# A change to a kernel

A Trainium2 kernel in raw Bass. Each change is traced through the code before it is run; then its result is given, and at the end why.

## The inputs

From the reference program:

~~~python
kernel_name = 'mk_adj_ffn_d1_adj_r2_77c9ef'
~~~

The reference program's inputs, by name, type and shape:

~~~text
x: float32 [10000, 128]
adj: float32 [10000, 10000]
L0_gnn_item_feat: float32 [10000, 128]
L0_gnn_W_item: float32 [128, 128]
L0_gnn_b_item: float32 [128]
L0_gnn_W_user: float32 [128, 128]
L0_gnn_b_user: float32 [128]
L0_ffn_W_gat: float32 [128, 16]
L0_ffn_att_src: float32 [4, 4]
L0_ffn_att_dst: float32 [4, 4]
L0_ffn_b_gat: float32 [16]
L0_ffn_ln_gamma: float32 [16]
L0_ffn_ln_beta: float32 [16]
L0_ffn_W1: float32 [4, 128, 256]
L0_ffn_b1: float32 [4, 256]
L0_ffn_W2: float32 [4, 256, 128]
L0_ffn_b2: float32 [4, 128]
L0_ffn_edge_index: int32 [2, 524288]
~~~

## The kernel

This version passes the check below. Parts that the changes do not touch are left out, as marked.

~~~python
from contextlib import ExitStack
import concourse.bass as bass
from concourse import mybir
ALU = mybir.AluOpType
ACT = mybir.ActivationFunctionType
F32 = mybir.dt.float32
BF16 = mybir.dt.bfloat16
I32 = mybir.dt.int32
AX_X = mybir.AxisListType.X
P = 128
SRC_BITS = 14
LO_BITS = 7
BIG = float(2.0 ** 100)
# ... lines 14 to 17 left out
def center(v, link, agg, bias, squares, col, blocks):
    _, _, width = agg.shape
    link(v.tensor_tensor(agg, agg, bias[:, :].unsqueeze(1).broadcast_to([P, blocks, width]), ALU.add))
# ... lines 21 to 45 left out
            link(v.tensor_tensor(cmpb[:, :, 0:j], sj.broadcast_to([P, blocks, j]), score[:, :, 0:j], ALU.is_gt))
            link(v.tensor_tensor(order[:, :, 0:j], order[:, :, 0:j], cmpb[:, :, 0:j], ALU.add))
    link(v.tensor_reduce(col[:, 0, :], score[:, :, :], AX_X, ALU.max))
    return v.tensor_tensor(cmpb[:, :, :], score[:, :, :],
                           col[:, 0, :].unsqueeze(2).broadcast_to([P, blocks, exp]), ALU.subtract)
def share_gates(v, link, order, gexp, col, gate, blocks):
    exp = order.shape[2]
    link(v.scalar_tensor_tensor(out=gexp[:, :, :], in0=order[:, :, :], scalar=1.5, in1=gexp[:, :, :],
                                op0=ALU.is_lt, op1=ALU.mult))
    link(v.tensor_reduce(col[:, 1, :], gexp[:, :, :], AX_X, ALU.add))
    link(v.reciprocal(col[:, 5, :], col[:, 1, :]))
    return v.tensor_tensor(gate, gexp[:, :, :], col[:, 5, :].unsqueeze(2).broadcast_to([P, blocks, exp]), ALU.mult)
def adj_ffn_kernel(nc, x, adj, item_feat, W_item, b_item, W_user, b_user, W_gat, att_src, att_dst, b_gat,
                   ln_gamma, ln_beta, W1, b1, W2, b2, edge_index, out):
    N, D = x.shape
    NI = item_feat.shape[0]
    E = edge_index.shape[1]
    HEADS, EXP = att_src.shape
    HE = HEADS * EXP
    FF = W1.shape[2]
    ROW = HE + 2 * HEADS
    BATCH = 512
    NB = -(-N // BATCH)
    GR = BATCH // 32
    LAST_ROWS = N - (NB - 1) * BATCH
    LAST_COLS = -(-LAST_ROWS // 32) * 32
# ... lines 72 to 78 stand in the diff
    LW = max(LOADS) * 32
    CHUNKS = LOADS
    assert sum(CHUNKS) == KT
    COFF = [sum(CHUNKS[:c]) for c in range(len(CHUNKS))]
    NCH = len(CHUNKS)
    PER = NCH // NLD
# ... lines 85 to 91 stand in the diff
    VC = 2 * VH
    UC = 480
    NBLK = NB * BATCH // P
    TPB = 6
    CAP = TPB * P
    HG = 8
    PARTS = 3
    TRI = 3
    NTRI = BATCH // P * TPB // TRI
    ROWS_AS = NTRI * PARTS * HEADS
    TINY = float(2.0 ** -126)
    OUT_OF_LIST = 131072
    EMPTY = 200 << SRC_BITS
    HIST_FROM = 11
    HIST_N = 22
    NSIDE = 3
    SIDE_LAG = 2
    HIST_LAST = VC // HG - (NB - 1 - HIST_FROM) * HIST_N
    BASE_AFTER = 6
    PAIRS = NBLK // 2
    SHARE = 4096
    MOST = 2000
    ROUND = float(3 * 2 ** 22)
    assert NBLK % 2 == 0 and MOST + UC < SHARE and MOST > CAP
    assert VC % (2 * HG) == 0 and HIST_N % 2 == 0 and HIST_LAST > 0
    lists = nc.dram_tensor("edge_lists", [NBLK * CAP, 1], I32).ap()
    lanes_dram = nc.dram_tensor("edge_lanes", [NBLK, CAP], BF16).ap()
    with ExitStack() as ctx:
# ... lines 120 to 126 left out
        iota_lane = sb("iota_lane", [P, P], BF16)
        lane_col = sb("lane_col", [P, 1])
        iota_blk = sb("iota_blk", [P, NBLK])
        part_sel = sb("part_sel", [ROWS_AS, NTRI, HEADS, P], BF16)
        onesb = sb("onesb", [PARTS, P], BF16)
        clamp_count = sb("clamp_count", [P, NBLK])
        left_count = sb("left_count", [P, 1], I32)
        source = sb("source", [P, NBLK * TPB], I32)
        pass_one = ctx.enter_context(ExitStack())
        def hsb(name, shape, dt=F32):
            return pass_one.enter_context(nc.sbuf_tensor(name, shape, dt))
        slot = hsb("slot", [P, UC], I32)
        pay = hsb("pay", [P, UC], I32)
        w_userT = hsb("w_userT", [P, P])
        w_rows = hsb("w_rows", [P, ROW])
        bias_user = hsb("bias_user", [P, 1])
        h_items = hsb("h_items", [P, KT, D])
        h_rest = hsb("h_rest", [RES, D])
        prep = ctx.enter_context(ExitStack())
        def psb(name, shape, dt=F32):
            return prep.enter_context(nc.sbuf_tensor(name, shape, dt))
        def psem(name):
            return prep.enter_context(nc.semaphore(name))
        edge_x = psb("edge_x", [P, HC], I32)
        edge_y = psb("edge_y", [P, HC], I32)
        bufA = psb("bufA", [P, HC], I32)
# ... lines 153 to 160 stand in the diff
        side_lane = psb("side_lane", [P, NSIDE, HG, P], BF16)
# ... lines 162 to 168 stand in the diff
        both = psb("both", [P, PAIRS])
        hist_ps = prep.enter_context(nc.psum_tensor("hist_ps", [NBLK, P], F32))
        base_ps = prep.enter_context(nc.psum_tensor("base_ps", [P, NBLK], F32))
        s_ld = psem("edges_loaded")
        s_free = psem("edge_buffers_free")
        s_ldy = psem("second_destinations_loaded")
        s_ldx = psem("second_sources_loaded")
        s_const = psem("constants_ready")
        s_prep = psem("prep_step")
        s_hot = psem("onehots_ready")
        s_side = psem("lane_sides_ready")
        s_cum = psem("running_counts_read")
        s_step = psem("counts_parted")
        s_clamp = psem("counts_turned")
        s_hist = psem("onehots_used")
        s_z = psem("histogram_cleared")
        s_tot = psem("totals_ready")
        s_base = psem("bases_ready")
        s_left = psem("leftover_ready")
        s_leftp = psem("leftover_summed")
        s_slot = psem("slots_ready")
        e_halves = edge_index.rearrange("a (p h c) -> a h p c", p=P, h=2)
        def prep_steps(dve, v):
            n = [0]
            def step(ins, width=0):
                n[0] += 1
                ins.then_inc(s_prep, 1)
                yield 0.1 + width / 960.0
                dve.wait_ge(s_prep, n[0])
            def compact(key, shift, length, spare, marks, kept):
                for bit in compact_stages(length):
                    nxt = 2 * bit
                    last = nxt >= length
                    m = min(length - bit, kept) if last else length - bit
                    yield from step(v.tensor_scalar(marks[:, bit:bit + m], shift[:, bit:bit + m], bit, None,
                                                    ALU.bitwise_and), m / 2)
                    if not last:
                        yield from step(v.scalar_tensor_tensor(out=spare[:, nxt:length], in0=marks[:, nxt:length],
                                                               scalar=0.0, in1=shift[:, nxt:length],
                                                               op0=ALU.is_equal, op1=ALU.mult), length - nxt)
                        if length - bit > nxt:
                            yield from step(v.copy_predicated(spare[:, nxt:length - bit], marks[:, nxt + bit:length],
                                                              shift[:, nxt + bit:length]), length - nxt - bit)
                    yield from step(v.copy_predicated(key[:, 0:m], marks[:, bit:bit + m], key[:, bit:bit + m]), m)
                    spare, shift = shift, spare
            invalid, holes = bufA[:, :].bitcast(F32), bufB[:, :].bitcast(F32)
            for h, (code, src) in enumerate(((edge_x, edge_y), (edge_y, edge_x))):
# ... lines 216 to 219 left out
                yield from step(v.tensor_scalar(invalid, code[:, :], float(N), None, ALU.is_ge), HC / 2)
                yield from step(v.tensor_tensor_scan(holes, invalid, invalid, 0.0, ALU.add, ALU.max), HC)
                yield from step(v.scalar_tensor_tensor(out=bufC[:, :], in0=invalid, scalar=0.0, in1=holes,
                                                       op0=ALU.is_equal, op1=ALU.mult), HC)
                yield from step(v.tensor_scalar(nval[:, h:h + 1], holes[:, HC - 1:HC], -1.0, float(HC),
                                                ALU.mult, ALU.add))
                yield from step(v.tensor_scalar(code[:, :], code[:, :], SRC_BITS, None, ALU.logical_shift_left), HC / 2)
                if h == 1:
                    dve.wait_ge(s_ldx, 16)
                yield from step(v.tensor_scalar(src[:, :], src[:, :], float(N - 1), None, ALU.min), HC / 2)
                yield from step(v.tensor_tensor(code[:, :], code[:, :], src[:, :], ALU.bitwise_or), HC)
                if h == 0:
                    v.nop().then_inc(s_free, 1)
                yield from compact(code[:, :], bufC[:, :], HC, bufB[:, :], bufA[:, :], VH)
                yield from step(v.tensor_copy(valid[:, h * VH:(h + 1) * VH], code[:, 0:VH]), VH / 2)
                if h == 0:
                    v.nop().then_inc(s_free, 1)
            dve.wait_ge(s_const, 1)
            dst_i, work, live_i, clamped_i, loose_i = (t[:, 0:VC] for t in (bufA, bufB, bufC, edge_x, edge_y))
            live, clamped, loose = live_i.bitcast(F32), clamped_i.bitcast(F32), loose_i.bitcast(F32)
            for h in range(2):
                yield from step(v.tensor_scalar(live[:, h * VH:(h + 1) * VH], iota_col[:, :], nval[:, h:h + 1], None,
                                                ALU.is_lt), VH / 2)
            yield from step(v.tensor_scalar(work, valid[:, :], (1 << SRC_BITS) - 1, None, ALU.bitwise_and), VC / 2)
            yield from step(v.scalar_tensor_tensor(out=clamped, in0=work, scalar=float(N - 1), in1=live,
                                                   op0=ALU.is_ge, op1=ALU.mult), VC)
            yield from step(v.scalar_tensor_tensor(out=loose, in0=work, scalar=float(N - 1), in1=live,
                                                   op0=ALU.is_lt, op1=ALU.mult), VC)
# ... lines 248 to 272 stand in the diff
            yield from step(v.tensor_scalar(c[6], c[6], float(NBLK - 1), None, ALU.min), UC / 2)
            yield from step(v.tensor_scalar(live2, iota_col[:, 0:UC], nval[:, 2:3], None, ALU.is_lt), UC / 2)
            yield from step(v.scalar_tensor_tensor(out=blk_of, in0=live2, scalar=float(P), in1=c[6],
                                                   op0=ALU.mult, op1=ALU.add), UC)
            yield from step(v.tensor_scalar(keep, blk_of, float(P + PAIRS), None, ALU.is_ge), UC / 2)
            yield from step(v.scalar_tensor_tensor(out=pair_of, in0=keep, scalar=float(-PAIRS), in1=blk_of,
                                                   op0=ALU.mult, op1=ALU.add), UC)
            yield from step(v.tensor_scalar(share, keep, 1.0 / SHARE - 1.0, 1.0, ALU.mult, ALU.add), UC / 2)
            yield from step(v.memset(rank, 0.0), UC / 2)
            first, second = tot[:, 0:PAIRS], tot[:, PAIRS:NBLK]
            for b in range(PAIRS):
                yield from step(v.scalar_tensor_tensor(out=same, in0=pair_of, scalar=iota_blk[:, b:b + 1], in1=share,
                                                       op0=ALU.is_equal, op1=ALU.mult,
                                                       accum_out=both[:, b:b + 1]), UC)
            yield from step(v.tensor_scalar(first, both[:, :], ROUND, None, ALU.add))
            yield from step(v.tensor_scalar(first, first, -ROUND, None, ALU.add))
            yield from step(v.tensor_tensor(second, both[:, :], first, ALU.subtract))
            yield from step(v.tensor_scalar(second, second, float(SHARE), None, ALU.mult))
            v.nop().then_inc(s_tot, 1)
            yield "bases"
            dve.wait_ge(s_base, 1)
            yield from step(v.tensor_scalar(base[:, :], base_ps[:, :], float(MOST), None, ALU.min))
            yield from step(v.scalar_tensor_tensor(out=both[:, :], in0=base[:, PAIRS:NBLK], scalar=1.0 / SHARE,
                                                   in1=base[:, 0:PAIRS], op0=ALU.mult, op1=ALU.add))
            for b in range(PAIRS):
                yield from step(v.scalar_tensor_tensor(out=same, in0=pair_of, scalar=iota_blk[:, b:b + 1], in1=share,
                                                       op0=ALU.is_equal, op1=ALU.mult), UC)
                yield from step(v.tensor_tensor_scan(count, same, same, both[:, b:b + 1], ALU.add, ALU.max), UC)
                yield from step(v.copy_predicated(rank, same.bitcast(I32), count), UC)
            yield from step(v.tensor_scalar(same, rank, -0.305, ROUND, ALU.add, ALU.add), UC / 2)
            yield from step(v.tensor_scalar(same, same, -ROUND, None, ALU.add), UC / 2)
            yield from step(v.tensor_tensor(rank, rank, same, ALU.subtract), UC)
            yield from step(v.scalar_tensor_tensor(out=rank, in0=rank, scalar=float(SHARE), in1=same,
                                                   op0=ALU.mult, op1=ALU.subtract), UC)
            yield from step(v.tensor_tensor(rank, rank, keep, ALU.mult), UC)
            yield from step(v.tensor_tensor(rank, rank, same, ALU.add), UC)
            yield from step(v.scalar_tensor_tensor(out=keep, in0=rank, scalar=float(CAP), in1=live2,
                                                   op0=ALU.is_le, op1=ALU.mult), UC)
            yield from step(v.tensor_tensor_scan(count, live2, keep, 0.0, ALU.add, ALU.subtract), UC)
            yield from step(v.scalar_tensor_tensor(out=same, in0=blk_of, scalar=float(CAP), in1=rank,
                                                   op0=ALU.mult, op1=ALU.add), UC)
            yield from step(v.tensor_scalar(same, same, float(-(P * CAP + 1 + OUT_OF_LIST)), None, ALU.add), UC / 2)
            yield from step(v.tensor_tensor(same, same, keep, ALU.mult), UC)
            yield from step(v.tensor_scalar(slot[:, :], same, float(OUT_OF_LIST), None, ALU.add), UC / 2)
            v.nop().then_inc(s_slot, 1)
            yield from step(v.tensor_scalar(nval[:, 0:2], nval[:, 0:2], float(-VH), 0.0, ALU.add, ALU.max))
            yield from step(v.tensor_scalar(nval[:, 2:3], nval[:, 2:3], float(-UC), 0.0, ALU.add, ALU.max))
            yield from step(v.tensor_reduce(nval[:, 3:4], nval[:, 0:3], AX_X, ALU.add))
            yield from step(v.tensor_tensor(nval[:, 4:5], nval[:, 3:4], count[:, UC - 1:UC], ALU.add))
# ... lines 322 to 332 left out
        with setup:
# ... lines 334 to 347 left out
            empties = ssb("empties", [P, NBLK * TPB], I32)
# ... lines 349 to 363 left out
            def _(sp):
                sp.dma_start(edge_x[:, :], e_halves[1, 0]).then_inc(s_ld, 16)
                sp.dma_start(edge_y[:, :], e_halves[0, 0]).then_inc(s_ld, 16)
# ... lines 367 to 382 left out
            def _(pool):
# ... lines 384 to 414 left out
                pool.dma_start(edge_y[:, :], e_halves[1, 1]).then_inc(s_ldy, 16)
# ... lines 416 to 495 left out
        table = nc.dram_tensor("node_table", [NB * BATCH, ROW], F32).ap()
        one = ExitStack()
        with one:
            def osb(name, shape, dt=F32):
                return one.enter_context(nc.sbuf_tensor(name, shape, dt))
            def sem(name):
                return one.enter_context(nc.semaphore(name))
            osb("raw_starts_here", [P, 24])
            raw = osb("raw", [P, NRAW, GR * LW])
            turned = osb("turned", [P, NT, GR * CW])
            raw_rest = osb("raw_rest", [32, GR, 32])
            turned_rest = osb("turned_rest", [32, GR, 32])
            list_rows = bufA[0:NBLK, 0:CAP]
            lane_rows = bufB[0:NBLK, 0:CAP // 2].bitcast(BF16)
            xt = osb("xt", [P, 2, 4, D])
            u = osb("u", [P, 4, D])
            uT = osb("uT", [P, BATCH])
            rT = osb("rT", [P, BATCH])
            x1 = osb("x1", [P, 2, 4, D])
            y = osb("y", [P, 4, D])
            yT = osb("yT", [P, BATCH])
            rows = osb("rows", [P, 2, 4, ROW])
            ignored = osb("ignored", [P, 2, 4, D], BF16)
            eps_col = osb("eps_col", [P, 1])
            total = osb("total", [P, 2, 4])
            minus = osb("minus", [P, 2, 4])
            spread = osb("spread", [P, 2, 4])
# ... lines 523 to 530 stand in the diff
            y_ps = one.enter_context(nc.psum_tensor("y_ps", [P, 4, P], F32))
            row_ps = one.enter_context(nc.psum_tensor("row_ps", [P, 4, ROW], F32))
            s_raw = [sem(f"adj_loaded{k}") for k in range(NRAW)]
            s_turn = sem("adj_turned")
            s_mm = sem("chunk_multiplied")
            s_rawr = sem("rest_loaded")
            s_turnr = sem("rest_turned")
            s_mmr = sem("rest_multiplied")
            s_x = [sem(f"x_loaded{k}") for k in range(2)]
            s_sum = sem("row_sums_ready")
            s_mean = sem("means_ready")
            s_sq = sem("square_sums_ready")
            s_dev = sem("deviations_ready")
            s_inv = sem("inverses_ready")
            s_u = sem("u_ready")
            s_ut = sem("u_turned")
            s_utc = sem("uT_copied")
            s_wu = sem("batch_multiplied")
            s_relu = sem("relu_done")
            s_rt = sem("r_turned")
            s_x1 = sem("x1_ready")
            s_y = sem("y_ready")
            s_yt = sem("y_turned")
            s_ytc = sem("yT_copied")
            s_row = sem("rows_projected")
            s_rowc = sem("rows_copied")
# ... lines 557 to 582 left out
            def half(i, par):
                return i // 2 if isinstance(i, int) else (i - par) // 2
            def turned_before(i, c):
                return i * NCH + (c - NRAW + 1) * PER
# ... lines 587 to 595 left out
            def load_span(eng, i, c, quads):
                nb = LOADS[c]
                wait_alone(eng, s_turn, turned_before(i, c))
                for q in quads:
                    c0 = QW * q + 32 * LOFF[c]
                    load_rows(eng, i, raw[32 * q:32 * q + 32, c % NRAW, 0:GR * 32 * nb].rearrange(
                        "p (g w) -> p g w", g=GR), slice(c0, c0 + 32 * nb), s_raw[c % NRAW])
            block = one.enter_context(nc.Block())
            @block.gpsimd
            def _(pool):
                pool.wait_ge(s_free, 2)
                pool.dma_start(edge_x[:, :], e_halves[0, 1]).then_inc(s_ldx, 16)
                pool.wait_ge(s_slot, 1)
                for j in range(UC):
# ... lines 610 to 612 left out
                pool.wait_ge(s_scat, 16 * UC)
# ... lines 614 to 620 left out
            def _(sp):
                def body(i, par):
# ... lines 623 to 625 left out
                    def rows_of(t, n, i):
                        at = i * BATCH
                        return t[at:at + n, :] if isinstance(at, int) else t[bass.ds(at, n), :]
# ... lines 629 to 632 left out
                    sp.dma_start(xt[:, par, 0:whole_x, :],
                                 rows_of(x, whole_x * P, i).rearrange("(t p) f -> p t f", p=P)).then_inc(s_x[par], 16)
                    if over_x:
                        sp.dma_start(xt[0:over_x, par, whole_x, :], x[u0 + whole_x * P:u0 + n_rows, :]
                                     ).then_inc(s_x[par], 16)
                    wait_alone(sp, s_turnr, i)
                    load_rows(sp, i, raw_rest[:, :, 0:RES], slice(KT * P, NI), s_rawr)
                    for c in range(NLD):
# ... lines 641 to 643 left out
            def _(pe):
                def histogram(g0, n, c):
                    for idx in range(c * n // NCH, (c + 1) * n // NCH):
                        pe.wait_ge(s_hot, g0 + idx + 1)
                        pe.wait_ge(s_side, g0 + idx + 1)
                        for j in range(HG):
# ... lines 650 to 652 left out
                        mm.then_inc(s_hist, 1)
                def turn_r(i):
                    pe.wait_ge(s_relu, i)
                    wait(pe, s_x1, i - 1)
                    for k in range(4):
                        mm = nc.tensor.transpose(r_ps[:, k, :], rT[:, k * P:(k + 1) * P], ident[:, :])
                    mm.then_inc(s_rt, 1)
                def turn_y(i):
                    pe.wait_ge(s_y, i)
                    wait(pe, s_ytc, i - 1)
                    for k in range(4):
                        mm = nc.tensor.transpose(y_ps[:, k, :], y[:, k, :], ident[:, :])
                    mm.then_inc(s_yt, 1)
                def project(i):
                    pe.wait_ge(s_ytc, i)
                    wait(pe, s_rowc, i - 1)
                    for k in range(4):
                        mm = nc.tensor.matmul(row_ps[:, k, :], yT[:, k * P:(k + 1) * P], w_rows[:, :],
                                              start=(k == 0), stop=True, skip_group_check=True)
                    mm.then_inc(s_row, 1)
                def body(i, par, hist=None):
                    first = isinstance(i, int) and i == 0
                    cols = LAST_COLS if isinstance(i, int) and i == NB - 1 else BATCH
                    wait(pe, s_relu, i - 1)
                    pe.wait_ge(s_turnr, i + 1)
                    nc.tensor.matmul(acc[par][:, 0:cols], h_rest[:, :], turned_rest[0:RES, 0:cols // 32, :], start=True, stop=False,
# ... lines 679 to 685 stand in the diff
                        mm.then_inc(s_mm, 1)
                        if hist is not None:
                            histogram(*hist, c)
                        if c == 2 and not first:
                            turn_r(i)
                        if c == 5:
                            pe.wait_ge(s_u, i + 1)
                            wait(pe, s_utc, i)
# ... lines 694 to 702 stand in the diff
                                     skip_group_check=True).then_inc(s_wu, 1)
                def tail(i, par):
                    turn_r(i)
                    turn_y(i)
                    project(i)
                for i in range(3):
                    body(i, i % 2)
                with pe.Fori(0, (BASE_AFTER - 2) // 2) as k:
                    body(k * 2 + 3, 1)
                    body(k * 2 + 4, 0)
                pe.wait_ge(s_tot, 1)
                nc.tensor.matmul(base_ps[:, :], tri[:, :], tot[:, :], start=True, stop=True).then_inc(s_base, 1)
                with pe.Fori(0, (HIST_FROM - 1 - BASE_AFTER) // 2) as k:
                    body(k * 2 + BASE_AFTER + 1, 1)
                    body(k * 2 + BASE_AFTER + 2, 0)
                pe.wait_ge(s_z, 1)
                nc.tensor.matmul(hist_ps[:, :], hot_blk[:, 0, 0, :], side_lane[:, 0, 0, :], start=True, stop=False,
                                 skip_group_check=True).then_inc(s_hist, 2)
                for i in range(HIST_FROM, NB):
                    body(i, i % 2, ((i - HIST_FROM) * HIST_N, HIST_N if i < NB - 1 else HIST_LAST))
                pe.wait_ge(s_left, 1)
                nc.tensor.matmul(base_ps[:, 0:1], ones[:, :], nval[:, 4:5], start=True, stop=True).then_inc(s_leftp, 1)
                tail(NB, 0)
                pe.wait_ge(s_step, 2)
                nc.tensor.transpose(base_ps[:, :], stepped[:, :], ident[0:NBLK, 0:NBLK]).then_inc(s_clamp, 1)
            @block.scalar
            def _(act):
                def relu(i, par):
                    act.wait_ge(s_wu, i)
                    wait(act, s_rt, i - 1)
                    nc.scalar.activation(rT[:, :], acc[par][:, :], ACT.Relu, bias=bias_user[:, 0:1]).then_inc(s_relu, 1)
                def deviate(src, which, value):
# ... lines 735 to 742 left out
                    for k in range(4):
                        ins = nc.scalar.activation(ignored[:, 1, k, :], src[:, k, :], ACT.Square,
                                                   bias=minus[:, which, k:k + 1],
# ... lines 746 to 748 left out
                    nc.scalar.activation(dev[:, which, :], spread[:, which, :], ACT.Sqrt, bias=eps_col[:, :],
                                         scale=1.0 / D).then_inc(s_dev, 1)
                def normalize(dst, src, which, value):
                    act.wait_ge(s_inv, value)
                    for k in range(4):
                        ins = nc.scalar.activation(dst[:, k, :], src[:, k, :], ACT.Identity,
                                                   bias=shift[:, which, k:k + 1], scale=rdev[:, which, k:k + 1])
                    return ins
                def turn_out(i):
                    act.wait_ge(s_yt, i)
                    wait(act, s_row, i - 1)
                    wait(act, s_ytst, (i - 1) * 16)
                    nc.scalar.activation(yT[:, :], y_ps[:, :, :], ACT.Copy).then_inc(s_ytc, 1)
                    act.wait_ge(s_ytc, i)
                    act.dma_start(yT_dram[i - 1] if isinstance(i, int) else
                                  yT_dram[bass.ds(i - 1, 1)].rearrange("a p c -> p (a c)"), yT[:, :]).then_inc(s_ytst, 16)
                def rows_out(i, par):
                    act.wait_ge(s_row, i)
                    wait(act, s_rowst[par], half(i - 1, par) * 16)
                    nc.scalar.activation(rows[:, par, :, :], row_ps[:, :, :], ACT.Copy).then_inc(s_rowc, 1)
                    act.wait_ge(s_rowc, i)
                    act.dma_start(dram_rows(table, i), rows[:, par, :, :]).then_inc(s_rowst[par], 16)
                def dram_rows(t, i):
                    at = (i - 1) * BATCH
                    r = t[at:at + BATCH, :] if isinstance(at, int) else t[bass.ds(at, BATCH), :]
                    return r.rearrange("(t p) f -> p t f", p=P)
                def sides(i, c):
                    if c < 0:
                        i, c = i - 1, c + NCH
                    if not isinstance(i, int) or i < HIST_FROM:
                        return
                    g0, n = (i - HIST_FROM) * HIST_N, HIST_N if i < NB - 1 else HIST_LAST
                    for g in range(g0 + c * n // NCH, g0 + (c + 1) * n // NCH):
# ... lines 782 to 788 stand in the diff
                    sides(i, c - SIDE_LAG)
                def body(i, par):
                    first = isinstance(i, int) and i == 0
                    if first:
                        act.wait_ge(s_zero, 1)
                    for c in range(0, 3):
                        load(i, c)
                    act.wait_ge(s_x[par], half(i, par) * 16 + 16 + (16 if isinstance(i, int) and i == NB - 1 else 0))
                    deviate(xt[:, par, :, :], 0, 1 if first else i * 2)
                    for c in range(3, 5):
                        load(i, c)
                    if not first:
                        relu(i, 1 - par)
                    load(i, 5)
                    normalize(u, xt[:, par, :, :], 0, 1 if first else i * 2).then_inc(s_u, 1)
                    for c in range(6, 9):
                        load(i, c)
                    act.wait_ge(s_ut, i + 1)
                    wait(act, s_wu, i)
                    nc.scalar.activation(uT[:, :], u_ps[:, :, :], ACT.Copy).then_inc(s_utc, 1)
                    load(i, 9)
# ... lines 810 to 825 stand in the diff
                def tail(i, par):
                    for c in range(SIDE_LAG):
                        sides(i, c - SIDE_LAG)
                    relu(i, 1)
                    act.wait_ge(s_x1, i)
                    deviate(x1[:, 1, :, :], 1, i * 2)
                    normalize(y, x1[:, 1, :, :], 1, i * 2).then_inc(s_y, 1)
                    act.dma_start(dram_rows(x1_dram, i), x1[:, 1, :, :]).then_inc(s_x1st[1], 16)
                    turn_out(i)
                    rows_out(i, 1)
                    for k in range(2):
                        act.wait_ge(s_x1st[k], NB // 2 * 16)
                        act.wait_ge(s_rowst[k], NB // 2 * 16)
                    act.wait_ge(s_ytst, NB * 16)
                for i in range(3):
                    body(i, i % 2)
                with act.Fori(0, (HIST_FROM - 3) // 2) as k:
                    body(k * 2 + 3, 1)
                    body(k * 2 + 4, 0)
                act.wait_ge(s_z, 1)
                for i in range(HIST_FROM, NB):
                    body(i, i % 2)
                tail(NB, 0)
            @block.vector
            def _(dve):
                v = nc.vector
                at = [0, 0]
                def link(ins):
                    at[1] += 1
                    ins.then_inc(s_dve, 1)
                    dve.wait_ge(s_dve, at[0] + at[1])
# ... lines 857 to 861 left out
                def add_x(i, par):
                    dve.wait_ge(s_rt, i)
                    wait(dve, s_x1st[par], half(i - 1, par) * 16)
                    dve.wait_ge(s_x[par], half(i - 1, par) * 16 + 16 + (16 if isinstance(i, int) and i == NB else 0))
                    v.tensor_tensor(x1[:, par, :, :], r_ps[:, :, :], xt[:, par, :, :], ALU.add).then_inc(s_x1, 1)
                def onehots(g0, n, c):
                    for idx in range(c * n // NCH, (c + 1) * n // NCH):
                        dve.wait_ge(s_hist, g0 + idx + 1 if not isinstance(g0 + idx, int) or g0 + idx else 2)
                        for j in range(HG):
                            at_e = (g0 + idx) * HG + j
                            edge = blk_edge[:, at_e:at_e + 1] if isinstance(at_e, int) else blk_edge[:, bass.ds(at_e, 1)]
                            ins = v.tensor_scalar(hot_blk[:, idx % 2, j, :], iota_tail[:, :], edge, None, ALU.is_equal)
                        ins.then_inc(s_hot, 1)
                going = [True]
                def prepare(i):
                    if going[0] or i > BASE_AFTER:
                        going[0] = run_prep(prep_chain, RANK_US if i > BASE_AFTER else PREP_US)
                def body(i, par, hist=None):
                    first = isinstance(i, int) and i == 0
                    at[0], at[1] = (0, 0) if first else ((i - 1) * 2 + 1, 0)
                    last = isinstance(i, int) and i == NB - 1
                    if first:
                        v.memset(xt[:, :, :, :], 0.0)
                        v.memset(eps_col[:, :], LN_EPS)
                        v.memset(raw_rest[:, :, :], 0.0).then_inc(s_zero, 1)
                    wait(dve, s_mmr, i)
                    dve.wait_ge(s_rawr, (i + 1) * 16 + (16 if last else 0))
                    v.transpose(turned_rest[:, :, :].rearrange("p g r -> p (g r)"),
                                raw_rest[:, :, :].rearrange("p g r -> p (g r)")).then_inc(s_turnr, 1)
                    for c, nb in enumerate(CHUNKS):
                        n = (LAST_COLS if last else BATCH) * nb
                        wait(dve, s_mm, i * NCH + c - NT + 1)
                        ld, piece = divmod(c, PER)
                        if piece == 0:
                            extra = 64 * (ld // NRAW + 1) if last else 0
# ... lines 897 to 903 stand in the diff
                        else:
                            prepare(i)
                        if c == 3:
# ... lines 907 to 913 stand in the diff
                    add_x(i, 1)
                    invert(1, i * 2)
                    dve.wait_ge(s_lists, 32)
                    v.tensor_scalar(source[:, :], source[:, :], (1 << SRC_BITS) - 1, None, ALU.bitwise_and)
                    link(v.tensor_scalar(list_rows, list_rows, SRC_BITS, None, ALU.logical_shift_right))
                    v.tensor_copy(lane_rows.rearrange("b (t p) -> b t p", p=P),
                                  list_rows.rearrange("b (p t) -> b t p", p=P)).then_inc(s_rows2, 1)
                    dve.wait_ge(s_hist, 2 + VC // HG)
                    v.tensor_copy(sided[:, :], hist_ps[:, :]).then_inc(s_cum, 1)
                    dve.wait_ge(s_leftp, 1)
                    v.tensor_copy(left_count[:, :], base_ps[:, 0:1])
                    dve.wait_ge(s_cum, 1)
                    v.tensor_tensor(stepped[:, 1:P], sided[:, 1:P], sided[:, 0:P - 1], ALU.subtract
                                    ).then_inc(s_step, 1)
                    v.tensor_tensor(stepped[:, 0:1], sided[:, 0:1], sided[:, P - 1:P], ALU.add).then_inc(s_step, 1)
                    dve.wait_ge(s_clamp, 1)
                    v.tensor_scalar(clamp_count[:, :], base_ps[:, :], 0.5, None, ALU.mult)
                for i in range(HIST_FROM):
                    body(i, i % 2)
                    if i == BASE_AFTER and going[0]:
                        going[0] = run_prep(prep_chain, 1e9)
                run_prep(prep_chain, 1e9)
                with dve.Fori(0, (NB - 1 - HIST_FROM) // 2) as k:
                    body(k * 2 + HIST_FROM, 1, (k * (2 * HIST_N), HIST_N))
                    body(k * 2 + HIST_FROM + 1, 0, (k * (2 * HIST_N) + HIST_N, HIST_N))
                body(NB - 1, 1, ((NB - 1 - HIST_FROM) * HIST_N, HIST_LAST))
# ... lines 940 to 959 left out
        assert NB % PAIR == 0
        two = ExitStack()
        with two:
# ... lines 963 to 1080 left out
            def _(sp):
# ... lines 1082 to 1096 left out
                def store(i):
                    sp.wait_ge(s_comb, i * UB + blocks_of(i))
                    at, n = i * BATCH, LAST_ROWS if i == NB - 1 else BATCH
                    whole, over = divmod(n, P)
                    sp.dma_start(out[at:at + whole * P, :].rearrange("(t p) f -> p t f", p=P),
                                 x1u[:, i % NX, 0:whole, :]).then_inc(s_outst[i % NX], 16)
                    if over:
                        sp.dma_start(out[at + whole * P:at + n, :], x1u[0:over, i % NX, whole, :]
# ... lines 1105 to 1136 left out
            def _(pe):
# ... lines 1138 to 1207 left out
                def body(i):
# ... lines 1209 to 1215 left out
                    def first(f):
# ... lines 1217 to 1227 left out
                    first(0)
# ... lines 1229 to 1231 left out
                    first(1)
# ... lines 1233 to 1236 left out
                    first(2)
# ... lines 1238 to 1241 left out
                    first(3)
# ... lines 1243 to 1247 left out
                    first(4)
# ... lines 1249 to 1254 left out
                    first(5)
# ... lines 1256 to 1263 left out
                    first(6)
# ... lines 1265 to 1267 left out
                    first(7)
# ... lines 1269 to 1278 left out
            def _(act):
# ... lines 1280 to 1308 left out
                def mask(i, k):
# ... lines 1310 to 1313 left out
                    nc.scalar.activation(maskT[:, i % 2, k * TP8:(k + 1) * TP8, :], hotT[:, i % 2, k * TP8:(k + 1) * TP8, :],
                                         ACT.Copy, bias=-BIG, scale=BIG).then_inc(s_mask, 1)
                def gelu(i, f):
# ... lines 1317 to 1320 left out
                    nc.scalar.activation(hidden[:, i % NHB, f, 0:cols_of(i)], hid_ps[:, 0:cols_of(i)], ACT.Gelu,
                                         bias=b1_sb[:, e, k:k + 1]).then_inc(s_gelu, 1)
# ... lines 1323 to 1589 left out
        with every:
# ... lines 1591 to 1596 left out
            all_src = gsb("all_src", [P, EC], I32)
            all_dst = gsb("all_dst", [P, EC], I32)
            col_src = gsb("col_src", [P, 1], I32)
# ... lines 1600 to 1669 left out
            def _(sp):
                left = sp.value_load(left_count[0:1, 0:1], min_val=0, max_val=E)
                with sp.If(left > 0):
# ... lines 1673 to 1683 left out
                    def body(b, n):
# ... lines 1685 to 1687 left out
                        at = (b % 4) * P
                        yb = yb[:, at:at + P] if isinstance(b, int) else yb[:, bass.ds(at, P)]
# ... lines 1690 to 1742 left out
            def _(act):
                left = act.value_load(left_count[0:1, 0:1], min_val=0, max_val=E)
                with act.If(left > 0):
# ... lines 1746 to 1753 left out
                    def body(b, n):
                        act.wait_ge(s_ghm, b + 1)
                        for f in range(EXP * HALF_FF):
                            e, k = divmod(f, HALF_FF)
                            ins = nc.scalar.activation(ghid[:, f, :], ghid_ps[f // 4][:, f % 4, :], ACT.Gelu,
                                                       bias=gb1[:, e, k:k + 1])
# ... lines 1760 to 1769 left out
            def _(dve):
                v = nc.vector
                at = [0, 0]
                def link(ins):
                    at[1] += 1
                    ins.then_inc(s_dve, 1)
                    dve.wait_ge(s_dve, at[0] + at[1])
                left = dve.value_load(left_count[0:1, 0:1], min_val=0, max_val=E)
                with dve.If(left > 0):
                    dve.wait_ge(s_gin, 16 * G_LOADS)
                    dve.wait_ge(s_gid, 1)
                    link(v.tensor_scalar(all_src[:, :], all_src[:, :], float(N - 1), None, ALU.min))
# ... lines 1782 to 1787 left out
                    SETUP = at[1]
                    COL_LINKS, BLK_LINKS = 4, 11
                    with dve.Fori(0, ALL_COLS) as k:
                        at[0], at[1] = k * (COL_LINKS + NBLK * BLK_LINKS) + SETUP, 0
# ... lines 1792 to 1802 left out
                        assert at[1] == COL_LINKS
                        with dve.Fori(0, NBLK) as b:
                            at[0], at[1] = k * (COL_LINKS + NBLK * BLK_LINKS) + b * BLK_LINKS + (SETUP + COL_LINKS), 0
# ... lines 1806 to 1831 left out
                            GOT = at[1]
                    assert GOT == BLK_LINKS, GOT
                    AFTER = ALL_COLS * (COL_LINKS + NBLK * BLK_LINKS) + SETUP
                    v.memset(gx1[:, :], 0.0).then_inc(s_gfree, 1)
                    def body(b, n):
                        at[0], at[1] = b * G_TAIL_LINKS + AFTER, 0
# ... lines 1838 to 1861 left out
                    assert at[1] == G_TAIL_LINKS, at[1]
# ... lines 1863 to 1880 left out
~~~

## The check

Each version is built for the chip and then run in the instruction-level simulator with its race detector on. The run must end, and the outputs must be finite and agree with the reference within bounds. A version can fail by a data race, a semaphore race, a deadlock, NaN or inf, wrong values, a read of memory that it has not written, or a refusal by the build. The simulator fills memory that was never written with NaN and refuses most reads of bytes that still belong to an earlier tile.

## Change 1, to the kernel above

~~~diff
--- before.py
+++ after.py
@@ -72,7 +72,7 @@
     KT = NI // P
     QW = KT * 32
     RES = NI - KT * P
-    LOADS = [5] * 6 + [4] * 12
+    LOADS = [6] * 3 + [5] * 12
     assert sum(LOADS) == KT
     LOFF = [sum(LOADS[:c]) for c in range(len(LOADS))]
     NLD = len(LOADS)
@@ -85,7 +85,7 @@
     CW = max(CHUNKS) * 32
     NRAW = 3
     NT = 2
-    assert NLD % NRAW == 0 and NCH % NT == 0
+    assert NLD % NRAW == 0 and NT == 2
     EC = E // P
     HC = EC // 2
     VH = 736
@@ -153,8 +153,12 @@
         bufB = psb("bufB", [P, HC], I32)
         bufC = psb("bufC", [P, HC], I32)
         valid = psb("valid", [P, VC], I32)
-        codeB = psb("codeB", [P, VC], I32)
-        blk_edge = valid[:, :].bitcast(F32)
+        blk_edge = edge_x[:, 0:VC].bitcast(F32)
+        TAIL = HC - VC
+        def lane_edges(e0, e1):
+            k, at = e0 // TAIL, VC + e0 % TAIL
+            assert (e1 - 1) // TAIL == k
+            return (bufC, edge_x, edge_y)[k][:, at:at + e1 - e0].bitcast(F32)
         iota_col = psb("iota_col", [P, VH])
         iota_tail = psb("iota_tail", [P, NBLK], BF16)
         tri = psb("tri", [P, P])
@@ -162,7 +166,6 @@
         sided = psb("sided", [NBLK, P])
         stepped = psb("stepped", [NBLK, P])
         hot_blk = psb("hot_blk", [P, 2, HG, NBLK], BF16)
-        lane_edge = psb("lane_edge", [P, VC])
         nval = psb("nval", [P, 5])
         tot = psb("tot", [P, NBLK])
         base = psb("base", [P, NBLK])
@@ -248,25 +251,27 @@
             yield from step(v.tensor_scalar(dst_i, valid[:, :], SRC_BITS, None, ALU.logical_shift_right), VC / 2)
             yield from step(v.tensor_scalar(dst_i, dst_i, float(N), None, ALU.min), VC / 2)
             yield from step(v.tensor_scalar(work, dst_i, P - 1, None, ALU.bitwise_and), VC / 2)
-            yield from step(v.tensor_scalar(lane_edge[:, :], work, -1.0, 0.5, ALU.mult, ALU.add), VC / 2)
-            yield from step(v.tensor_copy(codeB[:, :], valid[:, :]), VC / 2)
+            for e0 in range(0, VC, TAIL):
+                e1 = min(e0 + TAIL, VC)
+                yield from step(v.tensor_scalar(lane_edges(e0, e1), work[:, e0:e1], -1.0, 0.5, ALU.mult, ALU.add),
+                                (e1 - e0) / 2)
             yield from step(v.tensor_scalar(work, dst_i, LO_BITS, None, ALU.logical_shift_right), VC / 2)
-            yield from step(v.scalar_tensor_tensor(out=blk_edge[:, :], in0=clamped, scalar=float(P), in1=work,
+            yield from step(v.scalar_tensor_tensor(out=blk_edge, in0=clamped, scalar=float(P), in1=work,
                                                    op0=ALU.mult, op1=ALU.add), VC)
             yield from step(v.memset(side_lane[:, 0, 0, :], 0.0))
             yield from step(v.memset(hot_blk[:, 0, 0, :], 0.0))
             v.nop().then_inc(s_z, 1)
-            fixed, holes2, shift2, marks2 = dst_i.bitcast(F32), work.bitcast(F32), live_i, clamped_i
+            fixed, holes2, shift2, marks2 = dst_i.bitcast(F32), work.bitcast(F32), live_i, work
             yield from step(v.tensor_scalar(fixed, loose, 0.0, None, ALU.is_equal), VC / 2)
             yield from step(v.tensor_tensor_scan(holes2, fixed, fixed, 0.0, ALU.add, ALU.max), VC)
             yield from step(v.tensor_tensor(shift2, loose, holes2, ALU.mult), VC)
             yield from step(v.tensor_scalar(nval[:, 2:3], holes2[:, VC - 1:VC], -1.0, float(VC), ALU.mult, ALU.add))
-            yield from compact(codeB[:, :], shift2, VC, dst_i, marks2, UC)
+            yield from compact(valid[:, :], shift2, VC, dst_i, marks2, UC)
             c = [b[:, k * UC:(k + 1) * UC] for b in (bufA, bufB) for k in range(HC // UC)]
             blk_of, live2, same, count = (c[k].bitcast(F32) for k in range(4))
             rank, keep = c[4].bitcast(F32), c[5].bitcast(F32)
             pair_of, share = c[6].bitcast(F32), c[7].bitcast(F32)
-            short = codeB[:, 0:UC]
+            short = valid[:, 0:UC]
             yield from step(v.tensor_scalar(pay[:, :], short, (1 << (SRC_BITS + LO_BITS)) - 1, None,
                                             ALU.bitwise_and), UC / 2)
             yield from step(v.tensor_scalar(c[6], short, SRC_BITS + LO_BITS, None, ALU.logical_shift_right), UC / 2)
@@ -523,8 +528,8 @@
             dev = osb("dev", [P, 2, 4])
             rdev = osb("rdev", [P, 2, 4])
             shift = osb("shift", [P, 2, 4])
-            PREP_US = 1.1
-            RANK_US = 0.9
+            PREP_US = 1.32
+            RANK_US = 1.08
             acc = [one.enter_context(nc.psum_tensor(f"acc{k}", [P, BATCH], F32)) for k in range(2)]
             u_ps = one.enter_context(nc.psum_tensor("u_ps", [P, 4, P], F32))
             r_ps = one.enter_context(nc.psum_tensor("r_ps", [P, 4, P], F32))
@@ -679,7 +684,7 @@
                                      skip_group_check=True).then_inc(s_mmr, 1)
                     for c, nb in enumerate(CHUNKS):
                         pe.wait_ge(s_turn, i * NCH + c + 1)
-                        t = turned[:, c % NT, 0:GR * 32 * nb].rearrange("p (g b r) -> p g b r", g=GR, b=nb)
+                        t = turned[:, (par * NCH + c) % NT, 0:GR * 32 * nb].rearrange("p (g b r) -> p g b r", g=GR, b=nb)
                         for b in range(nb):
                             mm = nc.tensor.matmul(acc[par][:, 0:cols], h_items[:, COFF[c] + b, :], t[:, 0:cols // 32, b, :],
                                                   start=False, stop=False, skip_group_check=True)
@@ -694,9 +699,9 @@
                             for k in range(4):
                                 mm = nc.tensor.transpose(u_ps[:, k, :], u[:, k, :], ident[:, :])
                             mm.then_inc(s_ut, 1)
-                        if c == 12 and not first:
+                        if c == 11 and not first:
                             turn_y(i)
-                        if c == 14 and not first:
+                        if c == 13 and not first:
                             project(i)
                     pe.wait_ge(s_utc, i + 1)
                     nc.tensor.matmul(acc[par][:, 0:cols], w_userT[:, :], uT[:, 0:cols], start=False, stop=True,
@@ -782,7 +787,7 @@
                         act.wait_ge(s_hist, max(g - NSIDE, -1) + 3)
                         for j in range(HG):
                             ins = nc.scalar.activation(side_lane[:, g % NSIDE, j, :], iota_lane[:, :], ACT.Sign,
-                                                       bias=lane_edge[:, g * HG + j:g * HG + j + 1])
+                                                       bias=lane_edges(g * HG + j, g * HG + j + 1))
                         ins.then_inc(s_side, 1)
                 def load(i, c):
                     load_span(act, i, c, (2, 3))
@@ -810,16 +815,16 @@
                     if not first:
                         act.wait_ge(s_x1, i)
                         deviate(x1[:, 1 - par, :, :], 1, i * 2 + 1)
-                    for c in range(10, 13):
+                    for c in range(10, 12):
                         load(i, c)
                     if not first:
                         normalize(y, x1[:, 1 - par, :, :], 1, i * 2 + 1).then_inc(s_y, 1)
                         act.dma_start(dram_rows(x1_dram, i), x1[:, 1 - par, :, :]).then_inc(s_x1st[1 - par], 16)
-                    for c in range(13, 16):
+                    for c in range(12, 14):
                         load(i, c)
                     if not first:
                         turn_out(i)
-                    for c in range(16, 18):
+                    for c in range(14, NLD):
                         load(i, c)
                     if not first:
                         rows_out(i, 1 - par)
@@ -897,7 +902,7 @@
                             dve.wait_ge(s_raw[ld % NRAW], (i * (NLD // NRAW) + ld // NRAW + 1) * 64 + extra)
                         groups = n // (32 * nb)
                         span = raw[:, ld % NRAW, 0:GR * 32 * LOADS[ld]].rearrange("p (g w) -> p g w", g=GR)
-                        v.transpose(turned[:, c % NT, 0:n].rearrange("p (g w) -> p g w", g=groups),
+                        v.transpose(turned[:, (par * NCH + c) % NT, 0:n].rearrange("p (g w) -> p g w", g=groups),
                                     span[:, 0:groups, piece * nb * 32:(piece + 1) * nb * 32]).then_inc(s_turn, 1)
                         if hist is not None:
                             onehots(*hist, c)
@@ -907,7 +912,7 @@
                             invert(0, 1 if first else i * 2)
                         if c == 6 and not first:
                             add_x(i, 1 - par)
-                        if c == 10 and not first:
+                        if c == 9 and not first:
                             invert(1, i * 2 + 1)
                 def tail(i, par):
                     at[0], at[1] = (NB - 1) * 2 + 1, 0
~~~

### Trace

1. Hunks in diff order.
- `LOADS`: 18 loads become 15 (`[6] * 3 + [5] * 12`); this alters NLD, NCH, LW, CW, and the shapes of `raw` and `turned`.
- The assert becomes `NT == 2`, so NCH may be odd.
- `codeB` goes; `blk_edge` moves from `valid` to `edge_x[:, 0:VC]`; `lane_edges` names the tails of `bufC`, `edge_x`, `edge_y`.
- `lane_edge` goes.
- Prep steps: lane values are written in pieces, `blk_edge` is written over `clamped`, `marks2` becomes `work`, and `compact` works on `valid`.
- `PREP_US` and `RANK_US` grow.
- PE and DVE `turned` slots become `(par * NCH + c) % NT`.
- PE: `turn_y` goes to c == 11, `project` to c == 13.
- ACT: the bias comes from `lane_edges`; load groups become 10–11, 12–13 and 14.
- DVE: `invert(1, ...)` goes to c == 9.

2. Sizes. The sum is 18 + 60 = 78 = 30 + 48, so KT holds. NLD = NCH = 15, PER = 1, and 15 % 3 = 0.
`raw` was 3·16·160·4 = 30720 bytes per partition and is now 36864. `turned` goes from 20480 to 24576. Growth is 10240. VC = 1472, so `codeB` and `lane_edge` return 2·5888 = 11776. Net use shrinks by 1536 bytes. A 6-wide chunk needs 16·192 = 3072 elements, exactly the slot.

3. Does the `turned` slot alternate across batches? The global chunk is 15i + c, of parity i + c; `(par * 15 + c) % 2` has the same parity when par = i % 2. PE calls such as `body(k * 2 + 3, 1)` and DVE `body(k * 2 + HIST_FROM, 1, ...)` keep that. DVE waits `s_mm` ≥ 15i + c − 1, so chunk g−2 has been multiplied before its slot is rewritten. At batch 1, c = 0: slot 1, wait 14, chunk 13 used slot 1. It closes. `raw` slots stay c % 3, with `s_raw` at (5i + c//3 + 1)·64, consistent.

4. Aliases. Is `blk_edge` destroyed after its write? It lies on `clamped`, read in the same element order by the same `scalar_tensor_tensor`. The later user of that memory was `marks2 = clamped_i`, now `work`. `holes2` is also `work`, but its last read, `holes2[:, VC - 1:VC]` into `nval`, is a waited step before `compact`. `valid` is no longer overwritten by `blk_edge`, so compacting it in place replaces the copy. This is sound.

5. Do the tails survive? `live_i`, `clamped_i` and `loose_i` stop at VC, and the `c` slices use only `bufA` and `bufB`. The h = 1 source load of `edge_x` is awaited by `dve.wait_ge(s_ldx, 16)`; the matching `s_ldy` wait is in left-out lines. ACT reads after `act.wait_ge(s_z, 1)`, and the nop incrementing `s_z` follows waits on `s_prep`. HC = EC // 2 is 2048. Three tails must cover 1472, so TAIL ≥ 491 and HC ≥ 1963 are needed. `c[7]` already requires HC//UC ≥ 4, i.e. HC ≥ 1920, so only a narrow range would break the build. No finding here.

6. Order of the ACT stream against PE in histogram batches. Does each PE event ACT waits for come without a later ACT side? `load(i, c)` ends with `sides(i, c - SIDE_LAG)`, SIDE_LAG = 2. So chunk c's lane sides come out at load c + 2. PE runs `histogram(*hist, c)` right after chunk c's multiplications, before the `if c == ...` calls, with `pe.wait_ge(s_side, g0 + idx + 1)`.

7. `turn_y` at c == 11: `histogram(11)` needs sides(11), made at load 13. ACT's `turn_out(i)` stands after loads 12–13. This closes. `s_u` for c == 5: `normalize(u, ...)` needs `invert(0)` at DVE c == 3. There `onehots(3)` makes group 4 and needs group 2 of chunk 2, whose side is at load 4, ahead of that normalize. This closes. `invert(1)` at c == 9: `onehots(9)` makes group 13 and needs group 11 of chunk 8, whose side is at load 10. ACT reaches `normalize(y, ...)` only after load 11. This closes.

8. `project` at c == 13, in batch 11, the first with a histogram: g0 = 0, n = 22. `histogram(13)` covers range(13·22//15, 14·22//15) = range(19, 20), so group 19 is not empty. PE waits for `s_side` ≥ 20.
ACT in batch 11 ends its loads at `for c in range(14, NLD)`, that is load 14, which emits sides(12). That chunk covers range(17, 19). `s_side` therefore stands at 19, since one increment comes per group.
Group 19 comes from `sides(12, -2)`, which turns into batch 11, c = 13, inside `load(12, 0)` of the next body.

9. Can ACT get to `load(12, 0)`? Before it comes `rows_out(11, ...)` with `act.wait_ge(s_row, 11)`. `project` first runs in batch 1 and adds one per batch, so the eleventh increment is the `project(11)` in this batch at c == 13. PE issues it after `histogram(11's c = 13)`, which is waiting for side 20. PE waits on ACT for `s_side`, and ACT waits on PE for `s_row`. Queues do not pass over a blocked wait to a later call.

10. Could another increment break the cycle? The dummy matmul before the histogram gives `s_hist` 2, not `s_side`; the printed `s_side` increment is the one in `sides`. In the former counts, `project` stood at c == 14 of 18, its sides came at load 16, and `rows_out` came after load 17, so the cycle was absent there. With 15 chunks the last load that can serve is 14, which reaches only c == 12.

11. Remaining places. `PREP_US` only changes how steps are spread. DVE will also stop: `onehots(14)` makes groups 20 and 21, and group 21 needs group 19 consumed. That follows from the same cycle.

12. Weighing. The buffer moves and the slot parity hold as printed. The cycle between `histogram(13)`, `project` and `rows_out` in batch 11 does not depend on timing, so the forecast is that PE and ACT stop for ever there, before any output is compared.

Verdict before the run: it deadlocks (chance of passing: 3 in 100).

### Result

The version deadlocked.

~~~text
DeadlockException: Deadlock detected!
simulate(): machine quiescent with 21 timeline(s) still parked — deadlock:
  Core 0: PE waits for ACT, ACT waits for PE.
  The program has branches, so an instruction said to be still to come may never run.
  Core 0: PE is stuck at I-3998 (Matmult, kernel.py:655): lane_sides_ready (Sem107) is 19 and must be >= 20. ACT I-7824 (Activation, kernel.py:789) would add 1, but comes 12 instructions after I-7809, where ACT is stuck; 164 more instructions would add to it.
  Core 0: ACT is stuck at I-7809 
~~~

## Trying a fix

Steps 8 to 10 found it: `lane_sides_ready` stands at 19 where PE needs 20, in `histogram` at c == 13, while ACT's I-7809 is likely the `s_row` wait. The message is cut there. `project` must precede that histogram; c == 12 needs only sides from load 14.

~~~diff
--- before.py
+++ after.py
@@ -702,5 +702,5 @@
                         if c == 11 and not first:
                             turn_y(i)
-                        if c == 13 and not first:
+                        if c == 12 and not first:
                             project(i)
                     pe.wait_ge(s_utc, i + 1)
~~~

At c == 12, `histogram` needs groups 17 and 18, whose sides come with load 14, before `rows_out`. `project` also needs `s_ytc`, from `turn_out` after load 13, which needs only `turn_y` at c == 11. Group 19 then comes with the next body's load 0. No counts or space change. The remaining risk is a fault in the moved buffers or the tail, hidden so far by the stop. Chance of passing: 85 in 100.

The patched version passed the check.

The run confirms that with `project` at c == 12 the cycle is gone; it was not run on a chip. The patch cures the fault and gives up one chunk between `turn_y` and `project`. "Must precede" is too strong: emitting chunk 13's sides before `rows_out` would also break the cycle. `turn_out` does not need "only `turn_y`": it also waits `wait(act, s_row, i - 1)` and `wait(act, s_ytst, (i - 1) * 16)`, both of the batch before.

## Why change 1 failed

The rule comes from the code: in a histogram batch whose chunks all have groups, a PE call that ACT waits for after load L, and before load L + 1, must follow a chunk no later than L - SIDE_LAG. For `project`, which `rows_out` waits for after the last load, the limit is NCH - 1 - SIDE_LAG. Before the change that limit was 15 and `project` stood at c == 14; with 15 chunks it is 12. A chip would hang too (not run): the waits can never be met, and the Trainium skill's page on debugging hangs lists unsatisfiable semaphore waits as a cause.

The trace in hindsight. The forecast was right. Steps 8 to 10 decided it, and they hold: the run confirmed both the count and that PE and ACT wait for each other. Step 5 rests partly on a left-out line (the `s_ldy` wait); the patched version, which keeps those hunks, settles that they build and that the buffer moves and the slot parity pass the simulator together. Step 11's DVE stop is a consequence, not a second fault.

To carry over. When a loop's chunk count shrinks while one engine produces a fixed lag of chunks behind another, recompute for each cross-engine call the last chunk whose inputs the producing engine issues before its own wait for that call.
